# A change to a kernel

A Trainium2 kernel in raw Bass for eight cores. Each change is traced through the code before it is run; then its result is given, and at the end why.

## The inputs

From the reference program:

~~~python
kernel_name = 'mk_sandwich_d1_jaxref_2048_504ff4'
def setup_inputs(seed: int = 0):
    np.random.seed(seed)
    _w = jnp.asarray
    def _L0_attn_setup():
        import jax, jax.numpy as jnp
        import numpy as np
        NUM_HEADS = 16
        def _l2_normalize_complex(z):
            n = jnp.sqrt(jnp.sum(jnp.abs(z) ** 2, axis=-1, keepdims=True))
            return z / n
        key = jax.random.key(seed)
        k1, k2, k3, k4 = jax.random.split(key, 4)
        B, S, D = (4, 4096, 2048)
        scale = 1.0 / np.sqrt(D)
        return {'x': jax.random.normal(k1, (B, S, D), dtype=jnp.float32), 'W_q': jax.random.normal(k2, (D, D), dtype=jnp.float32) * scale, 'W_kv': jax.random.normal(k3, (D, D), dtype=jnp.float32) * scale, 'W_o': jax.random.normal(k4, (D, D), dtype=jnp.float32) * scale}
    _L0_attn_in = _L0_attn_setup()
    def _L0_ffn_setup():
        import jax, jax.numpy as jnp
        import numpy as np
        K = 2
        SCALING = 16.0 / 16.0
        key = jax.random.key(seed)
        ks = jax.random.split(key, 7)
        B, T, D, O, E, R = (2, 4096, 2048, 2048, 8, 16)
        return {'x': jax.random.normal(ks[0], (B, T, D), dtype=jnp.float32), 'W': jax.random.normal(ks[1], (O, D), dtype=jnp.float32) * (1.0 / np.sqrt(D)), 'b': jax.random.normal(ks[2], (O,), dtype=jnp.float32) * 0.02, 'lora_A': jax.random.normal(ks[3], (E, R, D), dtype=jnp.float32) * (1.0 / np.sqrt(D)), 'lora_B': jax.random.normal(ks[4], (E, O, R), dtype=jnp.float32) * 0.02, 'gate_w': jax.random.normal(ks[5], (E, D), dtype=jnp.float32) * 0.02, 'gate_b': jax.random.normal(ks[6], (E,), dtype=jnp.float32) * 0.02}
    _L0_ffn_in = _L0_ffn_setup()
    _d = {
        "L0_attn_x": _L0_attn_in["x"],
        "L0_attn_W_q": _L0_attn_in["W_q"],
        "L0_attn_W_kv": _L0_attn_in["W_kv"],
        "L0_attn_W_o": _L0_attn_in["W_o"],
        "L0_ffn_W": _L0_ffn_in["W"],
        "L0_ffn_b": _L0_ffn_in["b"],
        "L0_ffn_lora_A": _L0_ffn_in["lora_A"],
        "L0_ffn_lora_B": _L0_ffn_in["lora_B"],
        "L0_ffn_gate_w": _L0_ffn_in["gate_w"],
        "L0_ffn_gate_b": _L0_ffn_in["gate_b"],
    }
    _x0 = _d["L0_attn_x"]
    _d["L0_attn_x"] = jax.random.normal(jax.random.fold_in(jax.random.key(seed), 1), (8, 2048, 2048), dtype=_x0.dtype)
    del _x0
    return _d
~~~

## The kernel

This version passes the check below. Parts that the changes do not touch are left out, as marked.

~~~python
import numpy as np
import ml_dtypes
import concourse.bass as bass
import concourse.mybir as mybir
from concourse.bass_utils import run_bass_kernel_spmd
F32 = mybir.dt.float32
BF16 = mybir.dt.bfloat16
AF = mybir.ActivationFunctionType
ALU = mybir.AluOpType
D = 2048
S = 2048
NT = 16
HD = 128
NCH = 16
NSET = 16
EPS = 1e-5
NCORES = 8
BF = ml_dtypes.bfloat16
def _host_consts():
    j = np.arange(HD)
    f = np.arange(64)
    ang = 2.0 * np.pi * (np.outer(f, j) % HD) / HD
    alt = np.where(j % 2 == 0, 1.0, -1.0)
    fwd = np.zeros((HD, HD))
    fwd[:64] = np.cos(ang) / 8.0
    fwd[64:] = -np.sin(ang) / 8.0
    fwd[0] = (1.0 + alt) / 16.0
    fwd[64] = (1.0 - alt) / 16.0
    inv = np.zeros((HD, HD))
    inv[:, :64] = np.cos(ang).T / 128.0
    inv[:, 64:] = -np.sin(ang).T / 128.0
    inv[:, 0] = (1.0 + alt) / 256.0
    inv[:, 64] = (1.0 - alt) / 256.0
    bones = np.zeros((HD, HD))
    bones[:64, :64] = 1.0
    bones[64:, 64:] = 1.0
    sgn = -np.ones((HD, 1), dtype=np.float32)
    sgn[0] = 1.0
    sgn[64] = 1.0
    return dict(phit=np.ascontiguousarray(fwd.T).astype(BF), psi=inv.astype(BF),
                bones=bones.astype(BF), ident=np.eye(HD).astype(BF), sgn=sgn)
def slot_of(s, b):
    return 2 * b + s if s < 2 else 8 + 4 * (s - 2) + b
SLOTS = [(i % 2, i // 2) for i in range(8)] + [(s, b) for s in range(2, NSET) for b in range(4)]
LAST = len(SLOTS) - 1
NPART = [8, 8, 8, 4]
def fold_w_at(s, a):
    if s < 3:
        return 8 * s + 4 * a
    if s < 11:
        return 24 + 16 * (s - 3) + 4 * a
    return 152 + 8 * (s - 11) + 4 * a
def fold_o_at(h):
    return 24 + 16 * (h // 2) + 8 + 4 * (h % 2)
FIRST_FOLDS = [4, 5, 6, 7, 0, 1, 2, 3, 4, 5, 6, 7, 4, 5, 6, 7]
NFOLD = 192
def fold_bank(n):
    return FIRST_FOLDS[n] if n < 16 else 4 + n % 3
def fold_before(n):
    for m in range(n - 1, -1, -1):
        if fold_bank(m) == fold_bank(n):
            return m
    return None
def by_dve(n):
    return n < 24 and n % 2 == 1
def copied_act(n):
    return n // 2 + 1 if n < 24 else n - 11
def copied_dve(n):
    return (n + 1) // 2
def raw_slot_w(s, a):
    return 2 * s + a if s < 2 else a
def raw_count_w(s):
    return 1 if s < 2 else s
def ybank(t, nn):
    return 2 * ((2 * t + nn // 2) % 3) + nn % 2
def fbank(t, nn):
    return 2 * ((2 * (NT + t) + nn // 2) % 3) + nn % 2
def build_nc():
    nc = bass.Bass("TRN2", target_bir_lowering=False,
                   dynamic_dma_scratch_size=16384)
    xt_d = nc.dram_tensor("xt", [4, 128, 8192], F32, kind="ExternalInput")
    x_d = nc.dram_tensor("x", [S, D], F32, kind="ExternalInput")
    wq_d = nc.dram_tensor("wq", [D, D], F32, kind="ExternalInput")
    wkv_d = nc.dram_tensor("wkv", [D, D], F32, kind="ExternalInput")
    wot_d = nc.dram_tensor("wot", [D, D], F32, kind="ExternalInput")
    wt_d = nc.dram_tensor("wt", [D, D], F32, kind="ExternalInput")
    agw_d = nc.dram_tensor("agw", [128, NCH * 136], F32, kind="ExternalInput")
    bbt_d = nc.dram_tensor("bbt", [128, D], F32, kind="ExternalInput")
    bias_d = nc.dram_tensor("bias", [128, D], F32, kind="ExternalInput")
    gb_d = nc.dram_tensor("gb", [128, 8], F32, kind="ExternalInput")
    phit_d = nc.dram_tensor("phit", [HD, HD], BF16, kind="ExternalInput")
    psi_d = nc.dram_tensor("psi", [HD, HD], BF16, kind="ExternalInput")
    bones_d = nc.dram_tensor("bones", [HD, HD], BF16, kind="ExternalInput")
    ident_d = nc.dram_tensor("ident", [HD, HD], BF16, kind="ExternalInput")
    sgn_d = nc.dram_tensor("sgn", [HD, 1], F32, kind="ExternalInput")
    x1s_d = nc.dram_tensor("x1s", [S, D], BF16, kind="Internal")
    wos_d = nc.dram_tensor("wos", [128, 4 * 8192], BF16, kind="Internal")
    out_d = nc.dram_tensor("out", [S, D], F32, kind="ExternalOutput")
    XT = nc.alloc_sbuf_tensor("XT", [128, 32768], BF16)
    VH = nc.alloc_sbuf_tensor("VH", [128, 32768], BF16)
    WK = nc.alloc_sbuf_tensor("WK", [128, 39936], BF16)
    XTF = XT.bitcast(F32)
    WKF = WK.bitcast(F32)
    PHIT = nc.alloc_sbuf_tensor("PHIT", [HD, HD], BF16)
    PSI = nc.alloc_sbuf_tensor("PSI", [HD, HD], BF16)
    BONES = nc.alloc_sbuf_tensor("BONES", [HD, HD], BF16)
    IDENT = nc.alloc_sbuf_tensor("IDENT", [HD, HD], BF16)
    SM = nc.alloc_sbuf_tensor("SM", [128, 144], F32)
    RAW = [WK[:, i * 2048:(i + 1) * 2048] for i in range(4)]
    WF = [WK[:, 8192 + i * 4096:8192 + (i + 1) * 4096] for i in range(3)]
    KT = WK[:, 20480:24576]
    QT = WK[:, 24576:28672]
    KT2 = VH[:, 10 * 2048:12 * 2048]
    KC = WK[:, 28672:32768]
    SQ2 = [WK[:, 32768 + i * 1536:32768 + i * 1536 + 1024] for i in range(2)]
    SQS = [WK[:, 33792 + i * 1536:33792 + i * 1536 + 512] for i in range(2)]
    LNT = [WKF[:, 17920 + i * 512:17920 + (i + 1) * 512] for i in range(2)]
    INV = [WK[:, 37888 + i * 512:37888 + (i + 1) * 512] for i in range(2)]
    T1A = VH[:, 14 * 2048:16 * 2048]
    T1B = WK[:, 0:4096]
    STG = [VH[:, 12 * 2048:13 * 2048], VH[:, 13 * 2048:14 * 2048]]
    AGW = WK[:, 28672:30848]
    BBT = WK[:, 30848:32896]
    X = [WK[:, 32896:34944], WK[:, 34944:36992]]
    XN = WK[:, 36992:39040]
    XAS = [WK[:, 39040 + i * 128:39040 + (i + 1) * 128] for i in range(2)]
    XAST = [WK[:, 39296 + i * 128:39296 + (i + 1) * 128] for i in range(2)]
    BIAS = XTF[:, 2048:4096]
    X1R = [XT[:, 8192 + i * 2048:8192 + (i + 1) * 2048] for i in range(3)]
    Y = [XTF[:, 7168 + i * 2048:7168 + (i + 1) * 2048] for i in range(3)]
    def wchunk(c, lo, hi):
        base = WK if c < 14 else XT
        off = c * 2048 if c < 14 else (c - 14) * 2048
        return base[:, off + lo:off + hi]
    SGN = SM[:, 0:1]
    EPSC = SM[:, 1:2]
    ZERO = SM[:, 2:3]
    SUM = [SM[:, 3 + i:4 + i] for i in range(2)]
    NMEAN = [SM[:, 5 + i:6 + i] for i in range(2)]
    ST = SM[:, 8:32]
    MV = SM[:, 32:34]
    LV = SM[:, 34:35]
    RS = SM[:, 35:36]
    NMR = SM[:, 36:37]
# ... lines 145 to 148 left out
    GBB = SM[:, 72:80]
    LG = SM[:, 80:88]
    M8 = SM[:, 88:96]
    EX = SM[:, 96:104]
    W8 = SM[:, 104:112]
    NM1 = SM[:, 112:113]
    GS = SM[:, 113:114]
    GR = SM[:, 114:115]
    PS = nc.alloc_psum_tensor("PS", [128, 4096], F32)
    PSB = PS.bitcast(BF16)
    def bank(b, lo=0, hi=512):
        return PS[:, b * 512 + lo:b * 512 + hi]
    def spec(s):
        if s == 2:
            return KT2
        return KT if s % 2 == 0 else QT
    def spec_block(s, b):
        return spec(s).rearrange("p (r t) -> p r t", r=2)[:, :, b * 512:(b + 1) * 512]
    def sem(name):
        return nc.alloc_semaphore(name)
    d_phit, d_bones, d_sgn = sem("d_phit"), sem("d_bones"), sem("d_sgn")
    d_psi, d_ident, d_gb = sem("d_psi"), sem("d_ident"), sem("d_gb")
    d_raw = [sem("d_raw%d" % i) for i in range(4)]
    d_xt = [[sem("d_xt%d_%d" % (b, k)) for k in range(NPART[b])] for b in range(4)]
    d_stg = [[sem("d_stg%d%d" % (i, r)) for r in range(2)] for i in range(2)]
    d_wo = [sem("d_wo%d" % i) for i in range(4)]
    d_x = [sem("d_x%d" % i) for i in range(2)]
    d_w = [sem("d_w%d" % i) for i in range(16)]
    d_agw, d_bbt, d_bias = sem("d_agw"), sem("d_bbt"), sem("d_bias")
    d_x1s = [sem("d_x1s%d" % i) for i in range(2)]
    d_x1r = [sem("d_x1r%d" % i) for i in range(3)]
    d_out = [sem("d_out%d" % i) for i in range(3)]
    d_fin = [sem("d_fin%d" % i) for i in range(4)]
    folded = sem("pe_folded")
    projected = sem("pe_projected")
    normed = sem("pe_normed")
    multiplied = sem("pe_multiplied")
    headed = sem("pe_headed")
    turned = sem("pe_turned")
    transposed = sem("pe_transposed")
    fed = sem("pe_fed")
    summed = sem("act_summed")
    copied_a = sem("act_copied")
    evacuated = sem("act_evacuated")
    logged = sem("act_logged")
    inverted = sem("act_inverted")
    rstd_y = sem("act_rstd_y")
    rstd_x = sem("act_rstd_x")
    rstd_f = sem("act_rstd_f")
    exped = sem("act_exped")
    xnt_copied = sem("act_xnt_copied")
    turned_out = sem("act_turned_out")
    shifted = sem("act_shifted")
    eps_set = sem("dve_eps_set")
    centered = sem("dve_centered")
    copied_d = sem("dve_copied")
    squared = sem("dve_squared")
    scaled = sem("dve_scaled")
    scanned = sem("dve_scanned")
    qt_used = sem("dve_qt_used")
    vh_made = sem("dve_vh_made")
    var_y = sem("dve_var_y")
    x1_half = sem("dve_x1_half")
    var_x = sem("dve_var_x")
    xn_made = sem("dve_xn_made")
    maxed = sem("dve_maxed")
    gated = sem("dve_gated")
    added = sem("dve_added")
    var_f = sem("dve_var_f")
    nmr_made = sem("dve_nmr_made")
    finished = sem("dve_finished")
    def gpsimd_program(e):
        def load_w(s, a):
            i = raw_slot_w(s, a)
            if s == 2:
                e.wait_ge(folded, fold_w_at(0, a) + 4)
            elif s > 2:
                e.wait_ge(folded, fold_w_at(s - 1, a) + 4)
            src = wkv_d if s % 2 == 0 else wq_d
            h = 2 * (s // 2) + a
            e.dma_start(RAW[i], src.ap()[h * 128:(h + 1) * 128, :]).then_inc(d_raw[i], 16)
        def load_o(h):
            i = 2 + h % 2
            e.wait_ge(folded, fold_w_at(1, h) + 4 if h < 2 else fold_o_at(h - 2) + 4)
            e.dma_start(RAW[i], wot_d.ap()[h * 128:(h + 1) * 128, :]).then_inc(d_raw[i], 16)
        def load_xt(b):
            w = 8192 // NPART[b]
            for k in range(NPART[b]):
                e.dma_start(XT[:, b * 8192 + k * w:b * 8192 + (k + 1) * w],
                            xt_d.ap()[b, :, k * w:(k + 1) * w]).then_inc(d_xt[b][k], 16)
        for s in range(2):
            for a in range(2):
# ... lines 241 to 256 left out
        e.wait_ge(vh_made, 16)
        e.wait_ge(projected, LAST + 1)
        e.wait_ge(normed, LAST + 1)
        e.wait_ge(inverted, LAST + 1)
        for t in range(2):
            e.dma_start(X[t], x_d.ap()[t * 128:(t + 1) * 128, :]).then_inc(d_x[t], 16)
        for t in range(1, NT):
            if t < 15:
                e.dma_start(wchunk(t - 1, 0, 2048),
                            wt_d.ap()[(t - 1) * 128:t * 128, :]).then_inc(d_w[t - 1], 16)
            if t == 14:
                e.dma_start(AGW, agw_d.ap()).then_inc(d_agw, 16)
            if t == 15:
                e.dma_start(BBT, bbt_d.ap()).then_inc(d_bbt, 16)
                e.wait_ge(multiplied, 4 * 15 + 1)
                for c in (14, 15):
                    e.dma_start(wchunk(c, 0, 2048),
                                wt_d.ap()[c * 128:(c + 1) * 128, :]).then_inc(d_w[c], 16)
            if t + 1 < NT:
                u = t + 1
                e.wait_ge(d_x1s[u % 2], 16 * (u // 2))
                e.wait_ge(xn_made, u - 1)
                e.dma_start(X[u % 2], x_d.ap()[u * 128:(u + 1) * 128, :]).then_inc(d_x[u % 2], 16)
    def sync_program(e):
        e.dma_start(PHIT[:, :], phit_d.ap()).then_inc(d_phit, 16)
        e.dma_start(BONES[:, :], bones_d.ap()).then_inc(d_bones, 16)
        e.wait_ge(d_xt[0][NPART[0] - 1], 16)
        e.dma_start(SGN, sgn_d.ap()).then_inc(d_sgn, 16)
        e.dma_start(PSI[:, :], psi_d.ap()).then_inc(d_psi, 16)
        e.dma_start(IDENT[:, :], ident_d.ap()).then_inc(d_ident, 16)
        e.dma_start(GBB, gb_d.ap()).then_inc(d_gb, 16)
        for h in range(16):
            p, a = h // 2, h % 2
            e.wait_ge(copied_a, copied_act(fold_o_at(h) + 3))
            dst = wos_d.ap().rearrange("q (n c i) -> q n c i", n=4, c=16)
            src = STG[a].rearrange("q (n i) -> q n i", n=4)
            for r in range(2):
                e.dma_start(dst[a * 64:(a + 1) * 64, :, 2 * p + r, :],
                            src[r * 64:(r + 1) * 64]).then_inc(d_stg[a][r], 16)
        for a in range(2):
            for r in range(2):
                e.wait_ge(d_stg[a][r], 16 * 8)
        for nn in range(4):
            e.wait_ge(projected, slot_of(15, nn) + 1)
            e.dma_start(XT[:, nn * 8192:(nn + 1) * 8192],
                        wos_d.ap()[:, nn * 8192:(nn + 1) * 8192]).then_inc(d_wo[nn], 16)
        def load_x1(t):
            e.wait_ge(d_x1s[t % 2], 16 * (t // 2 + 1))
            if t >= 3:
                e.wait_ge(finished, t - 2)
            e.dma_start(X1R[t % 3], x1s_d.ap()[t * 128:(t + 1) * 128, :]).then_inc(d_x1r[t % 3], 16)
        for t in range(NT):
            if t == 15:
                e.wait_ge(multiplied, 4 * 15 + 1)
                e.dma_start(BIAS, bias_d.ap()).then_inc(d_bias, 16)
                e.wait_ge(multiplied, 4 * 15 + 2)
                for k in range(3):
                    load_x1(k)
            e.wait_ge(x1_half, 2 * t + 2)
            e.dma_start(x1s_d.ap()[t * 128:(t + 1) * 128, :], X[t % 2]).then_inc(d_x1s[t % 2], 16)
        for t in range(NT - 1):
            e.wait_ge(finished, t + 1)
            e.dma_start(out_d.ap()[t * 128:(t + 1) * 128, :], Y[t % 3]).then_inc(d_out[t % 3], 16)
            if t + 3 < NT:
                load_x1(t + 3)
        for ch in range(4):
            cs = slice(ch * 512, (ch + 1) * 512)
            e.wait_ge(finished, 16 + ch)
            e.dma_start(out_d.ap()[15 * 128:16 * 128, cs], Y[0][:, cs]).then_inc(d_fin[ch], 16)
        for k in range(3):
            e.wait_ge(d_out[k], 16 * 5)
        for ch in range(4):
            e.wait_ge(d_fin[ch], 16)
    def scalar_program(e):
        def sum_raw(s, a):
            i = raw_slot_w(s, a)
            e.wait_ge(d_raw[i], 16 * raw_count_w(s))
            k = 2 * s + a
            e.activation(RAW[i], RAW[i], AF.Identity, accum_out=SUM[k % 2]).then_inc(summed, 1)
        def copy_w(s, a, g):
            n = fold_w_at(s, a) + g
            e.wait_ge(folded, n + 1)
            if s >= 3 and g == 0:
                e.wait_ge(projected, slot_of(s - 3, 3) + 1)
            src = bank(fold_bank(n)).rearrange("p (c r f) -> p c r f", c=4, r=2)
            dst = WF[s % 3].rearrange("p (c r a f) -> p c r a f", c=16, r=2, a=2)[:, 4 * g:4 * g + 4, :, a, :]
            e.activation(dst, src, AF.Identity).then_inc(copied_a, 1)
        def copy_o(h, nn):
            n = fold_o_at(h) + nn
            e.wait_ge(folded, n + 1)
            if h >= 2 and nn == 0:
                for r in range(2):
                    e.wait_ge(d_stg[h % 2][r], 16 * (h // 2))
            e.activation(STG[h % 2][:, nn * 512:(nn + 1) * 512], bank(fold_bank(n)),
                         AF.Identity).then_inc(copied_a, 1)
        def evacuate(i):
            s, b = SLOTS[i]
            bk = 2 * (i % 2)
            e.wait_ge(projected, i + 1)
            if b == 0 and s >= 4 and s % 2 == 0:
                e.wait_ge(scanned, s // 2)
            if b == 0 and s >= 3 and s % 2 == 1:
                e.wait_ge(qt_used, s // 2)
            e.activation(spec_block(s, b), PS[:, bk * 512:(bk + 2) * 512].rearrange("p (r t) -> p r t", r=2),
                         AF.Identity).then_inc(evacuated, 1)
        def invert(i):
            e.wait_ge(normed, i + 1)
            e.activation(LNT[i % 2], bank(7), AF.Ln).then_inc(logged, 1)
            e.drain()
            if i >= 2:
                e.wait_ge(scaled, i - 1)
            e.activation(INV[i % 2], LNT[i % 2], AF.Exp, scale=-0.5).then_inc(inverted, 1)
# ... lines 369 to 398 left out
        for i, (s, b) in enumerate(SLOTS):
# ... lines 400 to 403 left out
            if b >= 2 and s <= 9:
# ... lines 405 to 411 left out
                copy_o(h, 3)
            elif fold and i == 8:
                copy_w(s + 1, b, 0)
                sum_raw(s + 1, 1)
# ... lines 416 to 418 left out
                copy_w(s + 1, b, 3)
            elif fold:
                copy_w(s + 1, b, 0)
                copy_w(s + 1, b, 1)
# ... lines 423 to 426 left out
                copy_w(s + 1, b, 3)
            else:
                if b == 3 and s + 2 < NSET:
                    sum_raw(s + 2, 0)
                invert(i - 1)
        evacuate(LAST)
        invert(LAST)
        def copy_xnt(t):
            for half in range(2):
                e.wait_ge(transposed, 2 * t + half + 1)
                dst = VH.rearrange("p (c n) -> p c n", c=16)[:, 8 * half:8 * half + 8, t * 128:(t + 1) * 128]
                src = PSB[:, (6 + half) * 1024:(7 + half) * 1024].rearrange("p (c n) -> p c n", c=8)
                e.activation(dst, src, AF.Identity).then_inc(xnt_copied, 1)
        for t in range(NT):
            e.wait_ge(var_y, t + 1)
            e.activation(LV, MV[:, 1:2], AF.Ln, bias=EPSC)
            e.drain()
            e.activation(RS, LV, AF.Exp, scale=-0.5).then_inc(rstd_y, 1)
            e.wait_ge(var_x, t + 1)
            e.activation(LV3, MV3[:, 1:2], AF.Ln, bias=EPSC)
            e.drain()
            e.activation(RS3, LV3, AF.Exp, scale=-0.5).then_inc(rstd_x, 1)
            if t < 15:
                copy_xnt(t)
        def gate(t):
            e.wait_ge(maxed, t + 1)
            e.activation(EX, LG, AF.Exp, bias=NM1).then_inc(exped, 1)
        def turn(t):
            e.wait_ge(turned, t + 1)
            if t >= 2:
                e.wait_ge(fed, 4 * (t - 2) + 4)
            e.activation(XAST[t % 2], PSB[:, 7 * 1024:7 * 1024 + 128], AF.Identity).then_inc(turned_out, 1)
        def rstd(t):
            e.wait_ge(var_f, t + 1)
            e.activation(LV, MV[:, 1:2], AF.Ln, bias=EPSC)
            e.drain()
            e.activation(RS, LV, AF.Exp, scale=-0.5).then_inc(rstd_f, 1)
        gate(0)
        turn(0)
        copy_xnt(15)
        for t in range(NT):
            if t + 1 < NT:
                gate(t + 1)
                turn(t + 1)
            rstd(t)
        e.wait_ge(nmr_made, 1)
        e.wait_ge(d_x1r[0], 16 * 6)
        for ch in range(1, 4):
            cs = slice(ch * 512, (ch + 1) * 512)
            e.activation(X1R[0][:, cs], X1R[0][:, cs], AF.Identity, bias=NMR).then_inc(shifted, 1)
    def vector_program(e):
        def center(s, a):
            i = raw_slot_w(s, a)
            k = 2 * s + a
            e.wait_ge(summed, k + 1)
            e.tensor_scalar_mul(NMEAN[k % 2], SUM[k % 2], -1.0 / D)
            e.drain()
            e.tensor_scalar(RAW[i], RAW[i], NMEAN[k % 2], None, ALU.add).then_inc(centered, 1)
        def copy_w(s, a, g):
            n = fold_w_at(s, a) + g
            e.wait_ge(folded, n + 1)
            src = bank(fold_bank(n)).rearrange("p (c r f) -> p c r f", c=4, r=2)
            dst = WF[s % 3].rearrange("p (c r a f) -> p c r a f", c=16, r=2, a=2)[:, 4 * g:4 * g + 4, :, a, :]
            e.tensor_copy(dst, src).then_inc(copied_d, 1)
        def square(i):
            s, b = SLOTS[i]
            src = spec_block(s, b)
            sq = SQ2[i % 2]
            e.wait_ge(evacuated, i + 1)
            if i >= 2:
                e.wait_ge(normed, i - 1)
            e.tensor_mul(sq.rearrange("p (r t) -> p r t", r=2), src, src)
            e.drain()
            e.tensor_add(SQS[i % 2], sq[:, 0:512], sq[:, 512:1024]).then_inc(squared, 1)
        def normalize(i):
            t = spec_block(*SLOTS[i])
            inv = INV[i % 2][:, None, :].broadcast_to([128, 2, 512])
            e.wait_ge(inverted, i + 1)
            e.tensor_mul(t, t, inv).then_inc(scaled, 1)
            e.drain()
        def scan(p, r):
            part = slice(r * 2048, (r + 1) * 2048)
            op = e.tensor_tensor_scan(KC[:, part], spec(2 * p)[:, part], ZERO.broadcast_to([128, 2048]),
                                      0.0, ALU.add, ALU.add)
            if r == 1:
                op.then_inc(scanned, 1)
                e.drain()
        def product_re(p):
# ... lines 515 to 525 left out
            e.drain()
            e.tensor_add(VH[:, 2 * p * 2048:(2 * p + 1) * 2048], lo, hi).then_inc(vh_made, 1)
            e.drain()
        def product_im(p):
            t1 = T1A if p < 7 else T1B
            lo, hi = t1[:, 0:2048], t1[:, 2048:4096]
            e.tensor_mul(lo, QT[:, 0:2048], KC[:, 2048:4096])
            e.tensor_mul(hi, QT[:, 2048:4096], KC[:, 0:2048]).then_inc(qt_used, 1)
            e.drain()
            e.tensor_add(VH[:, (2 * p + 1) * 2048:(2 * p + 2) * 2048], lo, hi).then_inc(vh_made, 1)
            e.drain()
        e.memset(ZERO, 0.0)
# ... lines 538 to 565 left out
        for i, (s, b) in enumerate(SLOTS):
# ... lines 567 to 586 left out
            elif b == 1:
                product_re(s // 2 - 1)
            elif b == 2:
                product_im(s // 2 - 1)
        square(LAST)
        normalize(LAST - 1)
        normalize(LAST)
        product_re(7)
        product_im(7)
        for t in range(NT):
            x = X[t % 2]
            for nn in range(4):
                e.wait_ge(multiplied, 4 * t + nn + 1)
                e.bn_stats(ST[:, 6 * nn:6 * nn + 6], bank(ybank(t, nn)))
            e.drain()
            e.bn_aggr(MV, ST).then_inc(var_y, 1)
            e.wait_ge(rstd_y, t + 1)
            e.scalar_tensor_tensor(NMR, MV[:, 0:1], -1.0, RS, ALU.mult, ALU.mult)
            e.drain()
            e.wait_ge(d_x[t % 2], 16 * (t // 2 + 1))
            e.tensor_scalar(x, x, NMR, None, ALU.add)
            e.drain()
            for half in range(2):
                b0 = ybank(t, 2 * half)
                hs = slice(half * 1024, (half + 1) * 1024)
                e.scalar_tensor_tensor(x[:, hs], PS[:, b0 * 512:(b0 + 2) * 512], RS, x[:, hs],
                                       ALU.mult, ALU.add).then_inc(x1_half, 1)
            e.drain()
            for ch in range(4):
                e.bn_stats(ST3[:, 6 * ch:6 * ch + 6], x[:, ch * 512:(ch + 1) * 512])
            e.drain()
            e.bn_aggr(MV3, ST3).then_inc(var_x, 1)
            e.wait_ge(rstd_x, t + 1)
            if t >= 1:
                e.wait_ge(transposed, 2 * t)
            e.tensor_scalar(XN, x, MV3[:, 0:1], RS3, ALU.subtract, ALU.mult).then_inc(xn_made, 1)
        def gate(t):
            e.wait_ge(headed, t + 1)
            if t == 0:
                e.wait_ge(d_gb, 16)
            e.tensor_add(LG, bank(6, 128, 136), GBB)
            e.drain()
            e.max(M8, LG)
            e.drain()
            e.tensor_scalar_mul(NM1, M8[:, 0:1], -1.0).then_inc(maxed, 1)
            e.wait_ge(exped, t + 1)
            e.scalar_tensor_tensor(W8, LG, M8[:, 1:2], EX, ALU.is_ge, ALU.mult, accum_out=GS)
            e.drain()
            e.reciprocal(GR, GS)
            e.drain()
            if t >= 2:
                e.wait_ge(turned, t - 1)
            e.scalar_tensor_tensor(XAS[t % 2].rearrange("p (a b) -> p a b", a=8),
                                   bank(6, 0, 128).rearrange("p (a b) -> p a b", a=8), GR,
                                   W8[:, :, None].broadcast_to([128, 8, 16]), ALU.mult,
                                   ALU.mult).then_inc(gated, 1)
        def add_bias(t, half):
            b0 = fbank(t, 2 * half)
            y = Y[t % 3][:, half * 1024:(half + 1) * 1024]
            e.wait_ge(fed, 4 * t + 2 * half + 2)
            if t == 0:
                e.wait_ge(d_bias, 16)
            if t >= 3:
                e.wait_ge(d_out[t % 3], 16 * (t // 3))
            e.tensor_add(y, PS[:, b0 * 512:(b0 + 2) * 512],
                         BIAS[:, half * 1024:(half + 1) * 1024]).then_inc(added, 1)
            e.drain()
            for k in range(2):
                ch = 2 * half + k
                e.bn_stats(ST[:, 6 * ch:6 * ch + 6], y[:, k * 512:(k + 1) * 512])
        def finish(t):
            y, x1 = Y[t % 3], X1R[t % 3]
            e.drain()
            e.bn_aggr(MV, ST).then_inc(var_f, 1)
            e.wait_ge(rstd_f, t + 1)
            e.scalar_tensor_tensor(NMR, MV[:, 0:1], -1.0, RS, ALU.mult, ALU.mult)
            e.drain()
            e.wait_ge(d_x1r[t % 3], 16 * (t // 3 + 1))
            e.tensor_scalar(x1, x1, NMR, None, ALU.add)
            e.drain()
            e.scalar_tensor_tensor(y, y, RS, x1, ALU.mult, ALU.add).then_inc(finished, 1)
# ... lines 668 to 675 left out
        for ch in (2, 3):
            cs = slice(ch * 512, (ch + 1) * 512)
            e.wait_ge(fed, 4 * 15 + ch + 1)
            e.tensor_add(y[:, cs], bank(fbank(15, ch)), BIAS[:, cs])
            e.drain()
# ... lines 681 to 694 left out
    def tensor_program(e):
        def free_fold_bank(n):
            m = fold_before(n)
            if m is None:
                return
            if by_dve(m):
                e.wait_ge(copied_d, copied_dve(m))
            else:
                e.wait_ge(copied_a, copied_act(m))
        def fold_w(s, a, g):
            n = fold_w_at(s, a) + g
            i = raw_slot_w(s, a)
            b = fold_bank(n)
            if g == 0:
                e.wait_ge(centered, 2 * s + a + 1)
            free_fold_bank(n)
            for k in range(4):
                c = 4 * g + k
                op = e.matmul(bank(b, k * 128, (k + 1) * 128), RAW[i][:, c * 128:(c + 1) * 128],
                              PHIT[:, :], start=True, stop=True)
            op.then_inc(folded, 1)
        def fold_o(h, nn):
            n = fold_o_at(h) + nn
            i = 2 + h % 2
            if nn == 0:
                e.wait_ge(d_raw[i], 16 * (2 + h // 2))
            if h == 0 and nn == 0:
                e.wait_ge(d_psi, 16)
            free_fold_bank(n)
            e.matmul(bank(fold_bank(n)), PSI[:, :], RAW[i][:, nn * 512:(nn + 1) * 512],
                     start=True, stop=True).then_inc(folded, 1)
        def spin(b, count):
            for _ in range(count):
                e.matmul(bank(b, 0, 128), PHIT[:, :], PHIT[:, :], start=True, stop=True)
        def project(i, r, c):
            s, b = SLOTS[i]
            op = e.matmul(bank(2 * (i % 2) + r), WF[s % 3][:, c * 256 + r * 128:c * 256 + (r + 1) * 128],
                          XT[:, b * 8192 + c * 512:b * 8192 + (c + 1) * 512],
                          start=(c == 0), stop=(c == NCH - 1))
            if (r, c) == (1, NCH - 1):
                op.then_inc(projected, 1)
        def begin_slot(i):
            s, b = SLOTS[i]
            if b == 0:
                n = fold_w_at(s, 1) + 3
                if by_dve(n):
                    e.wait_ge(copied_a, copied_act(n - 1))
                    e.wait_ge(copied_d, copied_dve(n))
                else:
                    e.wait_ge(copied_a, copied_act(n))
            if i >= 2:
                e.wait_ge(evacuated, i - 1)
        def part(i, k):
            b = SLOTS[i][1]
            m = NCH // NPART[b]
            if k == 0:
                begin_slot(i)
            if i % 2 == 0:
                e.wait_ge(d_xt[b][k], 16)
            for c in range(k * m, (k + 1) * m):
                for r in range(2):
                    project(i, r, c)
        def norm(i):
            e.wait_ge(squared, i + 1)
            if i == 0:
                e.wait_ge(d_bones, 16)
                e.wait_ge(copied_d, copied_dve(15))
            else:
                e.wait_ge(logged, i)
            e.matmul(bank(7), BONES[:, :], SQS[i % 2], start=True, stop=True).then_inc(normed, 1)
        e.wait_ge(d_phit, 16)
        spin(0, 128)
# ... lines 767 to 799 left out
        for i, (s, b) in enumerate(SLOTS):
# ... lines 801 to 803 left out
            fold = b < 2 and s + 1 < NSET
            first, step = (14, 5) if i == 8 else (4, 8)
            for r in range(2):
                for c in range(NCH):
                    project(i, r, c)
                    done = r * NCH + c + 1
                    g = (done - first) // step
                    at_fold = done == first + step * g and 0 <= g < 4
# ... lines 812 to 817 left out
        def multiply(t, nn, chunks):
            bk = ybank(t, nn)
            for c in chunks:
                op = e.matmul(bank(bk), VH[:, c * 2048 + t * 128:c * 2048 + (t + 1) * 128],
                              XT[:, nn * 8192 + c * 512:nn * 8192 + (c + 1) * 512],
                              start=(c == 0), stop=(c == NCH - 1))
            if c == NCH - 1:
                op.then_inc(multiplied, 1)
        def transpose_xn(t):
            e.wait_ge(xn_made, t + 1)
            for half in range(2):
                if t == 15 and half == 0:
                    e.wait_ge(gated, 1)
                elif t == 15:
                    e.wait_ge(turned_out, 1)
                elif t >= 1:
                    e.wait_ge(xnt_copied, 2 * t - 1 + half)
                for k in range(8):
                    c = 8 * half + k
                    op = e.transpose(PSB[:, (6 + half) * 1024 + k * 128:(6 + half) * 1024 + (k + 1) * 128],
                                     XN[:, c * 128:(c + 1) * 128], IDENT[:, :])
                op.then_inc(transposed, 1)
        e.wait_ge(evacuated, LAST)
        e.wait_ge(d_wo[0], 16)
        e.wait_ge(vh_made, 14)
        multiply(0, 0, range(14))
        norm(LAST)
        e.wait_ge(d_wo[1], 16)
        multiply(0, 1, range(14))
        e.wait_ge(evacuated, LAST + 1)
        e.wait_ge(d_wo[2], 16)
        multiply(0, 2, range(14))
# ... lines 850 to 856 left out
        multiply(0, 0, [15])
        for nn in range(1, 4):
            multiply(0, nn, [14, 15])
        for t in range(1, NT):
            for nn in range(4):
                u = 2 * t + nn // 2
                if u >= 3 and nn % 2 == 0:
                    e.wait_ge(x1_half, u - 2)
                if t == 1 and nn == 0:
                    multiply(1, 0, [14, 15])
                else:
                    multiply(t, nn, range(NCH))
            if t == 1:
                e.wait_ge(d_ident, 16)
                e.wait_ge(logged, LAST + 1)
            transpose_xn(t - 1)
        def head(t):
            if t == 0:
                e.wait_ge(d_agw, 16)
                e.wait_ge(xnt_copied, 2 * 15)
            elif t == 1:
                e.wait_ge(xnt_copied, 2 * 16)
            else:
                e.wait_ge(gated, t)
            for c in range(NCH):
                op = e.matmul(bank(6, 0, 136), VH[:, c * 2048 + t * 128:c * 2048 + (t + 1) * 128],
                              AGW[:, c * 136:(c + 1) * 136], start=(c == 0), stop=(c == NCH - 1))
            op.then_inc(headed, 1)
        def turn(t):
            e.wait_ge(gated, t + 1)
            if t >= 2:
                e.wait_ge(turned_out, t)
            e.transpose(PSB[:, 7 * 1024:7 * 1024 + 128], XAS[t % 2], IDENT[:, :]).then_inc(turned, 1)
        def feed(t, nn):
            u = 2 * t + nn // 2
            if nn % 2 == 0:
                if u < 3:
                    e.wait_ge(x1_half, 30 + u)
                else:
                    e.wait_ge(added, u - 2)
            for c in range(NCH):
                if t == 0 and nn == 0:
                    e.wait_ge(d_w[c], 16)
                e.matmul(bank(fbank(t, nn)), VH[:, c * 2048 + t * 128:c * 2048 + (t + 1) * 128],
                         wchunk(c, nn * 512, (nn + 1) * 512), start=(c == 0), stop=False)
        def feed_low(t, nn):
            if nn == 0:
                e.wait_ge(turned_out, t + 1)
            if t == 0 and nn == 0:
                e.wait_ge(d_bbt, 16)
            e.matmul(bank(fbank(t, nn)), XAST[t % 2], BBT[:, nn * 512:(nn + 1) * 512],
                     start=False, stop=True).then_inc(fed, 1)
        e.wait_ge(xnt_copied, 2)
        feed(0, 0)
        feed(0, 1)
        head(0)
        feed(0, 2)
        turn(0)
        feed(0, 3)
        transpose_xn(15)
        feed(1, 0)
        for nn in range(4):
            feed_low(0, nn)
        head(1)
        feed(1, 1)
        turn(1)
# ... lines 923 to 925 left out
        for nn in (2, 3):
            feed(1, nn)
            feed_low(1, nn)
        turn(2)
        for t in range(2, NT):
            for nn in range(4):
                feed(t, nn)
                feed_low(t, nn)
                if nn == 1 and t + 1 < NT:
                    head(t + 1)
            if t + 1 < NT:
                turn(t + 1)
    with nc.Block("main") as blk:
        @blk.sync
        def _(e):
            sync_program(e)
        @blk.gpsimd
        def _(e):
            gpsimd_program(e)
        @blk.scalar
        def _(e):
            scalar_program(e)
        @blk.vector
        def _(e):
            vector_program(e)
        @blk.tensor
        def _(e):
            tensor_program(e)
    return nc
_cached = {}
def _get_nc():
    if "nc" not in _cached:
        _cached["nc"] = build_nc()
    return _cached["nc"]
def make_in_maps(inputs):
    cs = _host_consts()
    W_q = np.asarray(inputs["L0_attn_W_q"], dtype=np.float32)
    W_kv = np.asarray(inputs["L0_attn_W_kv"], dtype=np.float32)
    W_o = np.asarray(inputs["L0_attn_W_o"], dtype=np.float32)
    W = np.asarray(inputs["L0_ffn_W"], dtype=np.float32)
    b = np.asarray(inputs["L0_ffn_b"], dtype=np.float32)
    lA = np.asarray(inputs["L0_ffn_lora_A"], dtype=np.float32)
    lB = np.asarray(inputs["L0_ffn_lora_B"], dtype=np.float32)
    gw = np.asarray(inputs["L0_ffn_gate_w"], dtype=np.float32)
    gb = np.asarray(inputs["L0_ffn_gate_b"], dtype=np.float32)
    x = np.asarray(inputs["L0_attn_x"], dtype=np.float32)
    wot = np.ascontiguousarray(W_o.T)
    wt = np.ascontiguousarray(W.T)
    A_allT = lA.reshape(128, D).T
    comb = np.concatenate([A_allT.reshape(NCH, 128, 128),
                           gw.T.reshape(NCH, 128, 8)], axis=2)
    agw = np.ascontiguousarray(comb.transpose(1, 0, 2)).reshape(128, NCH * 136)
    bbt = np.ascontiguousarray(lB.transpose(0, 2, 1)).reshape(128, D)
    bias = np.ascontiguousarray(np.broadcast_to(b[None, :], (128, D)))
    gbb = np.ascontiguousarray(np.broadcast_to(gb[None, :], (128, 8)))
    shared = dict(wq=np.ascontiguousarray(W_q), wkv=np.ascontiguousarray(W_kv),
                  wot=wot, wt=wt, agw=agw, bbt=bbt, bias=bias, gb=gbb, **cs)
    in_maps = []
    for core in range(NCORES):
        m = dict(shared)
        m["x"] = np.ascontiguousarray(x[core])
        m["xt"] = np.ascontiguousarray(
            x[core].reshape(4, 512, NCH, 128).transpose(0, 3, 2, 1)).reshape(4, 128, 8192)
        in_maps.append(m)
    return in_maps
def kernel(**inputs):
    nc = _get_nc()
    in_maps = make_in_maps(inputs)
    res = run_bass_kernel_spmd(nc, in_maps, core_ids=list(range(NCORES)))
    out = np.stack([np.asarray(r["out"], dtype=np.float32)
                    for r in res.results], axis=0)
    return out
~~~

## The check

Each version is built for the chip and then run in the instruction-level simulator with its race detector on. The run must end, and the outputs must be finite and agree with the reference within bounds. A version can fail by a data race, a semaphore race, a deadlock, NaN or inf, wrong values, a read of memory that it has not written, or a refusal by the build. The simulator fills memory that was never written with NaN and refuses most reads of bytes that still belong to an earlier tile.

## Change 1, to the kernel above

~~~diff
--- before.py
+++ after.py
@@ -72,9 +72,9 @@
 def raw_count_w(s):
     return 1 if s < 2 else s
 def ybank(t, nn):
+    return 2 * ((2 * t + nn // 2) % 4) + nn % 2
+def fbank(t, nn):
     return 2 * ((2 * t + nn // 2) % 3) + nn % 2
-def fbank(t, nn):
-    return 2 * ((2 * (NT + t) + nn // 2) % 3) + nn % 2
 def build_nc():
     nc = bass.Bass("TRN2", target_bir_lowering=False,
                    dynamic_dma_scratch_size=16384)
@@ -94,6 +94,7 @@
     ident_d = nc.dram_tensor("ident", [HD, HD], BF16, kind="ExternalInput")
     sgn_d = nc.dram_tensor("sgn", [HD, 1], F32, kind="ExternalInput")
     x1s_d = nc.dram_tensor("x1s", [S, D], BF16, kind="Internal")
+    xns_d = nc.dram_tensor("xns", [NT, 128, D], BF16, kind="Internal")
     wos_d = nc.dram_tensor("wos", [128, 4 * 8192], BF16, kind="Internal")
     out_d = nc.dram_tensor("out", [S, D], F32, kind="ExternalOutput")
     XT = nc.alloc_sbuf_tensor("XT", [128, 32768], BF16)
@@ -123,11 +124,23 @@
     BBT = WK[:, 30848:32896]
     X = [WK[:, 32896:34944], WK[:, 34944:36992]]
     XN = WK[:, 36992:39040]
+    XB = [WK[:, 28672:30720], WK[:, 30848:32896]]
     XAS = [WK[:, 39040 + i * 128:39040 + (i + 1) * 128] for i in range(2)]
     XAST = [WK[:, 39296 + i * 128:39296 + (i + 1) * 128] for i in range(2)]
     BIAS = XTF[:, 2048:4096]
     X1R = [XT[:, 8192 + i * 2048:8192 + (i + 1) * 2048] for i in range(3)]
     Y = [XTF[:, 7168 + i * 2048:7168 + (i + 1) * 2048] for i in range(3)]
+    def xb_index(t):
+        return t - 13 if t >= 14 else t % 2
+    def xb_uses(t):
+        return 0 if t == 15 else 7 if t == 14 else t // 2
+    def xblocks(t):
+        return (XB + [X[0]])[xb_index(t)]
+    def xn_rows(t):
+        k, g = t % 4, t // 4
+        return VH.rearrange("p (c n) -> p c n", c=16)[:, 4 * k:4 * k + 4, g * 512:(g + 1) * 512]
+    def xn(t, c):
+        return xn_rows(t)[:, :, c * 32:(c + 1) * 32]
     def wchunk(c, lo, hi):
         base = WK if c < 14 else XT
         off = c * 2048 if c < 14 else (c - 14) * 2048
@@ -177,6 +190,8 @@
     d_agw, d_bbt, d_bias = sem("d_agw"), sem("d_bbt"), sem("d_bias")
     d_x1s = [sem("d_x1s%d" % i) for i in range(2)]
     d_x1r = [sem("d_x1r%d" % i) for i in range(3)]
+    d_xns = [sem("d_xns%d" % i) for i in range(3)]
+    d_xn = [sem("d_xn%d" % i) for i in range(4)]
     d_out = [sem("d_out%d" % i) for i in range(3)]
     d_fin = [sem("d_fin%d" % i) for i in range(4)]
     folded = sem("pe_folded")
@@ -185,7 +200,6 @@
     multiplied = sem("pe_multiplied")
     headed = sem("pe_headed")
     turned = sem("pe_turned")
-    transposed = sem("pe_transposed")
     fed = sem("pe_fed")
     summed = sem("act_summed")
     copied_a = sem("act_copied")
@@ -196,7 +210,6 @@
     rstd_x = sem("act_rstd_x")
     rstd_f = sem("act_rstd_f")
     exped = sem("act_exped")
-    xnt_copied = sem("act_xnt_copied")
     turned_out = sem("act_turned_out")
     shifted = sem("act_shifted")
     eps_set = sem("dve_eps_set")
@@ -211,6 +224,7 @@
     x1_half = sem("dve_x1_half")
     var_x = sem("dve_var_x")
     xn_made = sem("dve_xn_made")
+    turned_x = sem("dve_turned_x")
     maxed = sem("dve_maxed")
     gated = sem("dve_gated")
     added = sem("dve_added")
@@ -265,13 +279,15 @@
                 e.dma_start(wchunk(t - 1, 0, 2048),
                             wt_d.ap()[(t - 1) * 128:t * 128, :]).then_inc(d_w[t - 1], 16)
             if t == 14:
+                e.wait_ge(d_xns[0], 64 * 7)
                 e.dma_start(AGW, agw_d.ap()).then_inc(d_agw, 16)
             if t == 15:
-                e.dma_start(BBT, bbt_d.ap()).then_inc(d_bbt, 16)
                 e.wait_ge(multiplied, 4 * 15 + 1)
                 for c in (14, 15):
                     e.dma_start(wchunk(c, 0, 2048),
                                 wt_d.ap()[c * 128:(c + 1) * 128, :]).then_inc(d_w[c], 16)
+                e.wait_ge(d_xns[1], 64 * 8)
+                e.dma_start(BBT, bbt_d.ap()).then_inc(d_bbt, 16)
             if t + 1 < NT:
                 u = t + 1
                 e.wait_ge(d_x1s[u % 2], 16 * (u // 2))
@@ -300,6 +316,19 @@
             e.wait_ge(projected, slot_of(15, nn) + 1)
             e.dma_start(XT[:, nn * 8192:(nn + 1) * 8192],
                         wos_d.ap()[:, nn * 8192:(nn + 1) * 8192]).then_inc(d_wo[nn], 16)
+        def store_xn(t):
+            e.wait_ge(turned_x, t + 1)
+            for a in range(4):
+                e.dma_start(xns_d.ap()[t].rearrange("(q i) (a n) -> a i q n", q=4, a=4)[a],
+                            xblocks(t).rearrange("p (q n) -> p q n", q=4)[32 * a:32 * a + 32]).then_inc(d_xns[xb_index(t)], 16)
+        def load_xn(g):
+            e.wait_ge(multiplied, 4 * (4 * g + 3) + 4)
+            e.wait_ge(d_xns[0], 64 * min(2 * g + 2, 7))
+            e.wait_ge(d_xns[1], 64 * (2 * g + 2))
+            if g == 3:
+                e.wait_ge(d_xns[2], 64)
+            for t in range(4 * g, 4 * g + 4):
+                e.dma_start(xn_rows(t), xns_d.ap()[t].rearrange("p (a n) -> p a n", a=4)).then_inc(d_xn[g], 16)
         def load_x1(t):
             e.wait_ge(d_x1s[t % 2], 16 * (t // 2 + 1))
             if t >= 3:
@@ -314,6 +343,10 @@
                     load_x1(k)
             e.wait_ge(x1_half, 2 * t + 2)
             e.dma_start(x1s_d.ap()[t * 128:(t + 1) * 128, :], X[t % 2]).then_inc(d_x1s[t % 2], 16)
+            store_xn(t)
+            if t in (4, 8, 12):
+                load_xn(t // 4 - 1)
+        load_xn(3)
         for t in range(NT - 1):
             e.wait_ge(finished, t + 1)
             e.dma_start(out_d.ap()[t * 128:(t + 1) * 128, :], Y[t % 3]).then_inc(d_out[t % 3], 16)
@@ -431,12 +464,6 @@
                 invert(i - 1)
         evacuate(LAST)
         invert(LAST)
-        def copy_xnt(t):
-            for half in range(2):
-                e.wait_ge(transposed, 2 * t + half + 1)
-                dst = VH.rearrange("p (c n) -> p c n", c=16)[:, 8 * half:8 * half + 8, t * 128:(t + 1) * 128]
-                src = PSB[:, (6 + half) * 1024:(7 + half) * 1024].rearrange("p (c n) -> p c n", c=8)
-                e.activation(dst, src, AF.Identity).then_inc(xnt_copied, 1)
         for t in range(NT):
             e.wait_ge(var_y, t + 1)
             e.activation(LV, MV[:, 1:2], AF.Ln, bias=EPSC)
@@ -446,8 +473,6 @@
             e.activation(LV3, MV3[:, 1:2], AF.Ln, bias=EPSC)
             e.drain()
             e.activation(RS3, LV3, AF.Exp, scale=-0.5).then_inc(rstd_x, 1)
-            if t < 15:
-                copy_xnt(t)
         def gate(t):
             e.wait_ge(maxed, t + 1)
             e.activation(EX, LG, AF.Exp, bias=NM1).then_inc(exped, 1)
@@ -463,7 +488,6 @@
             e.activation(RS, LV, AF.Exp, scale=-0.5).then_inc(rstd_f, 1)
         gate(0)
         turn(0)
-        copy_xnt(15)
         for t in range(NT):
             if t + 1 < NT:
                 gate(t + 1)
@@ -617,9 +641,13 @@
             e.drain()
             e.bn_aggr(MV3, ST3).then_inc(var_x, 1)
             e.wait_ge(rstd_x, t + 1)
-            if t >= 1:
-                e.wait_ge(transposed, 2 * t)
             e.tensor_scalar(XN, x, MV3[:, 0:1], RS3, ALU.subtract, ALU.mult).then_inc(xn_made, 1)
+            if t == 15:
+                e.wait_ge(d_x1s[0], 16 * 8)
+            elif t >= 2:
+                e.wait_ge(d_xns[xb_index(t)], 64 * xb_uses(t))
+            e.drain()
+            e.transpose(xblocks(t), XN).then_inc(turned_x, 1)
         def gate(t):
             e.wait_ge(headed, t + 1)
             if t == 0:
@@ -823,20 +851,6 @@
                               start=(c == 0), stop=(c == NCH - 1))
             if c == NCH - 1:
                 op.then_inc(multiplied, 1)
-        def transpose_xn(t):
-            e.wait_ge(xn_made, t + 1)
-            for half in range(2):
-                if t == 15 and half == 0:
-                    e.wait_ge(gated, 1)
-                elif t == 15:
-                    e.wait_ge(turned_out, 1)
-                elif t >= 1:
-                    e.wait_ge(xnt_copied, 2 * t - 1 + half)
-                for k in range(8):
-                    c = 8 * half + k
-                    op = e.transpose(PSB[:, (6 + half) * 1024 + k * 128:(6 + half) * 1024 + (k + 1) * 128],
-                                     XN[:, c * 128:(c + 1) * 128], IDENT[:, :])
-                op.then_inc(transposed, 1)
         e.wait_ge(evacuated, LAST)
         e.wait_ge(d_wo[0], 16)
         e.wait_ge(vh_made, 14)
@@ -860,30 +874,30 @@
         for t in range(1, NT):
             for nn in range(4):
                 u = 2 * t + nn // 2
-                if u >= 3 and nn % 2 == 0:
-                    e.wait_ge(x1_half, u - 2)
+                if u >= 4 and nn % 2 == 0:
+                    e.wait_ge(x1_half, u - 3)
                 if t == 1 and nn == 0:
                     multiply(1, 0, [14, 15])
                 else:
                     multiply(t, nn, range(NCH))
-            if t == 1:
-                e.wait_ge(d_ident, 16)
-                e.wait_ge(logged, LAST + 1)
-            transpose_xn(t - 1)
+                if t == 1 and nn == 1:
+                    e.wait_ge(logged, LAST + 1)
         def head(t):
             if t == 0:
                 e.wait_ge(d_agw, 16)
-                e.wait_ge(xnt_copied, 2 * 15)
-            elif t == 1:
-                e.wait_ge(xnt_copied, 2 * 16)
+                e.wait_ge(x1_half, 32)
             else:
                 e.wait_ge(gated, t)
+            if t % 4 == 0:
+                e.wait_ge(d_xn[t // 4], 64)
             for c in range(NCH):
-                op = e.matmul(bank(6, 0, 136), VH[:, c * 2048 + t * 128:c * 2048 + (t + 1) * 128],
+                op = e.matmul(bank(6, 0, 136), xn(t, c),
                               AGW[:, c * 136:(c + 1) * 136], start=(c == 0), stop=(c == NCH - 1))
             op.then_inc(headed, 1)
         def turn(t):
             e.wait_ge(gated, t + 1)
+            if t == 0:
+                e.wait_ge(d_ident, 16)
             if t >= 2:
                 e.wait_ge(turned_out, t)
             e.transpose(PSB[:, 7 * 1024:7 * 1024 + 128], XAS[t % 2], IDENT[:, :]).then_inc(turned, 1)
@@ -891,13 +905,13 @@
             u = 2 * t + nn // 2
             if nn % 2 == 0:
                 if u < 3:
-                    e.wait_ge(x1_half, 30 + u)
+                    e.wait_ge(x1_half, 29 + u)
                 else:
                     e.wait_ge(added, u - 2)
             for c in range(NCH):
                 if t == 0 and nn == 0:
                     e.wait_ge(d_w[c], 16)
-                e.matmul(bank(fbank(t, nn)), VH[:, c * 2048 + t * 128:c * 2048 + (t + 1) * 128],
+                e.matmul(bank(fbank(t, nn)), xn(t, c),
                          wchunk(c, nn * 512, (nn + 1) * 512), start=(c == 0), stop=False)
         def feed_low(t, nn):
             if nn == 0:
@@ -906,14 +920,13 @@
                 e.wait_ge(d_bbt, 16)
             e.matmul(bank(fbank(t, nn)), XAST[t % 2], BBT[:, nn * 512:(nn + 1) * 512],
                      start=False, stop=True).then_inc(fed, 1)
-        e.wait_ge(xnt_copied, 2)
+        e.wait_ge(d_xn[0], 64)
         feed(0, 0)
         feed(0, 1)
         head(0)
         feed(0, 2)
         turn(0)
         feed(0, 3)
-        transpose_xn(15)
         feed(1, 0)
         for nn in range(4):
             feed_low(0, nn)
@@ -957,6 +970,8 @@
     if "nc" not in _cached:
         _cached["nc"] = build_nc()
     return _cached["nc"]
+def by_blocks(w):
+    return w.reshape(4, 16, 32, -1).transpose(1, 0, 2, 3).reshape(D, -1)
 def make_in_maps(inputs):
     cs = _host_consts()
     W_q = np.asarray(inputs["L0_attn_W_q"], dtype=np.float32)
@@ -970,10 +985,10 @@
     gb = np.asarray(inputs["L0_ffn_gate_b"], dtype=np.float32)
     x = np.asarray(inputs["L0_attn_x"], dtype=np.float32)
     wot = np.ascontiguousarray(W_o.T)
-    wt = np.ascontiguousarray(W.T)
+    wt = np.ascontiguousarray(by_blocks(W.T))
     A_allT = lA.reshape(128, D).T
-    comb = np.concatenate([A_allT.reshape(NCH, 128, 128),
-                           gw.T.reshape(NCH, 128, 8)], axis=2)
+    comb = np.concatenate([by_blocks(A_allT).reshape(NCH, 128, 128),
+                           by_blocks(gw.T).reshape(NCH, 128, 8)], axis=2)
     agw = np.ascontiguousarray(comb.transpose(1, 0, 2)).reshape(128, NCH * 136)
     bbt = np.ascontiguousarray(lB.transpose(0, 2, 1)).reshape(128, D)
     bias = np.ascontiguousarray(np.broadcast_to(b[None, :], (128, D)))
~~~

### Trace

1. Hunks in order.
 - `ybank` now has period 4 over 8 banks; `fbank` is `2*((2t+nn//2)%3)+nn%2`.
 - New DRAM `xns_d` [16,128,2048] BF16.
 - `XB` = WK 28672:30720 and 30848:32896, with helpers `xb_index`, `xb_uses`, `xblocks`, `xn_rows`, `xn`.
 - Semaphores `d_xns[3]`, `d_xn[4]` and `turned_x` arrive; `transposed` and `xnt_copied` go.
 - gpsimd: AGW waits on `d_xns[0]`; BBT moves after chunks 14/15 and a `d_xns[1]` wait.
 - sync: `store_xn`, `load_xn`.
 - scalar: `copy_xnt` removed. vector: DVE transpose of XN. tensor: `transpose_xn` removed, bank waits shifted, lhsT becomes `xn(t, c)`.
 - host: `by_blocks` permutes the rows of wt and agw.

2. Values. The DVE transposes 32×32 blocks. Write p=32a+i (token) and column n=32m+j. Then XB[32a+j, 32m+i] = XN[32a+i, 32m+j], so a partition holds a feature j. `store_xn` takes XB rows 32a.., with free dim split q=4, n=512. The destination `"(q i) (a n) -> a i q n"` puts XB[32a+i', 512q+n] at xns row 32q+i', column 512a+n. Row 32q+j then holds features 512q+32m+j, with column 512a+32m+i.

3. `load_xn` views xns as `p (a n)`: row p, a, n=512, into `xn_rows(t)`: VH chunk 4k+a, columns g*512..+512. `xn(t,c)` takes [:, 4 chunks, c*32:(c+1)*32], so m=c. Its column index is (a,i), which is token 32a+i, and its partition 32q+j is feature 512q+32c+j. `by_blocks` reshapes rows to (4 q, 16 m, 32 j) and transposes to (m,q,j), so chunk c, partition 32q+j is feature 512q+32c+j. This matches. `wt` rows c*128.. and `agw` both use it; bbt is indexed by expert and rank, so it needs no permutation.

4. Operand legality. `xn(t,c)` is [128,4,32] as stationary operand, steps 2048 and 1: the partition is dim 0 and 128 columns result. Fast Weight Load asks for a constant column step, a speed matter only. DMA store: source [32,4,512], partition in dim 0; destination DRAM. Load: destination [128,4,512]. The DVE transpose is bf16 in and out, both starting at partition 0. The Trainium skill's VectorE page gives 32×32 blocks into SBUF, which is the reading used in step 2.

5. XB bytes. XB[0] = 28672:30720 lies in AGW's 28672:30848 and in old KC 28672:32768; XB[1] = BBT exactly. Chunks c<14 reach 14*2048=28672, so no overlap. KC is read by `product_re` on DVE, before the tile loop on that same queue, and `vh_made` plus drains end `product_im(7)`. The lines of `product_re` are partly left out, but KC's last printed reader is `product_im`, followed by drains. XB[0] is free on first use.

6. XB reuse. `xb_index`: t=14 gives 1, t=15 gives 2, otherwise t%2. So XB[0] serves t=0,2,..,12 (7 uses), XB[1] serves 1,3,..,13 and 14 (8 uses), and X[0] serves t=15. Each store adds 4×16=64. At t=2 the wait is 64*1 on index 0; at t=13, 64*6; at t=14, `xb_uses` = 7 gives 64*7, after t=13's store. For t=15: X[0] last held x of t=14 (u=14 even), stored by x1s on `d_x1s[0]`, 8 stores for t=0,2..14, so `16*8` closes. Is X[0] reloaded? u=16 is never loaded. The readers of X[0] at t=14 on DVE after x1_half are the bn_stats and the `tensor_scalar` into XN; `d_x1s[0]`=128 alone follows only x1_half.

7. Do those DVE reads of X[0] at t=14 precede the transpose's write? They are earlier on the same queue, with many drains in t=15 between. Closed.

8. XN write after read: at t+1 `tensor_scalar(XN,...)` overwrites XN, read by the transpose of t. The drain after bn_stats and others at t+1 stand between. The read after write inside one tile: `e.drain()` before `e.transpose`. At t=1 and 0 no d_xns wait, but the drain is there.

9. X buffer reload: gpsimd waits `d_x1s[u%2]` ≥ 16*(u//2) and `xn_made` ≥ u-1. For u=2: xn_made 1, x1s store 1. Unchanged. gpsimd at t=14 waits `d_xns[0] >= 448`, which needs the store of t=12; before that X[13] was loaded at t=12's pass. At pass 14 X[15] comes after the wait; tile 12 depends on nothing after. At pass t=15, `multiplied >= 61` comes first; X[15] was issued at pass 14. `d_xns[1] >= 512` needs store 14. No cycle.

10. The AGW bytes 28672:30848 end in 128 columns beyond XB[0]; all of XB[0]'s readers, the stores, are done at 448. The AGW load follows. BBT follows 512 on `d_xns[1]`. Semaphore thresholds on shared d_xns: four DMAs of 16, 64 a group; each next group is issued only after `turned_x`, which waits for the previous 64*use. At t=2: d_xns[0]≥64 before the transpose, so groups do not mix; the threshold 64*k is met only by full groups. For index 1 at t=14: 448 first, then 512. Sound.

11. `d_xn[g]`: four loads of 16, waited at 64. Sound. `d_xns[0]` in `load_xn`: g=0 min(2,7)=2 (t=0,2), g=1 4, g=2 6 (t≤10), g=3 min(8,7)=7. `d_xns[1]`: g=0 2 (t=1,3), g=3 8 includes 14. `d_xns[2]` 64 for t=15. All required DRAM rows have landed.

12. Is a wait with a value overtaken a semaphore race? For `load_xn(0)`, issued after `store_xn(4)`, d_xns[0]≥128 may meet increments 129..192 from the group of t=4. The wait reaches 128 only after groups 0 and 2 complete, as group 4 was issued after `turned_x` 5, whose transpose waited `d_xns[0] >= 128`. Ordered.

13. VH overwrite. `xn_rows(t)` of group g occupies tokens g*512..+512 in all chunks. The VH columns read by `multiply(t)` are t*128..; group g covers tiles 4g..4g+3. `load_xn(g)` waits `multiplied >= 4*(4g+3)+4`, the end of tile 4g+3. At g=0 it is 16. But `multiply(1,0,range(14))` or similar sits early and only helps. KT2, T1A, STG in VH are also earlier, consumed before vh_made. Closed. After `vh_made` 16, VH writers other than DMA are gone.

14. Deadlock on sync: after t=4 `load_xn(0)` waits `multiplied 16`, already implied by x1_half 10. At t=15, `multiplied 61`, BIAS load, `multiplied 62`, three `load_x1`, then `x1_half 32`. `load_x1(k)` waits old stores. Fine. `load_xn(3)` waits multiplied 64, after x1_half. Fine. PE multiplies of tile 15 need x1_half up to u=31: wait 28, met by tile 13. No cycle.

15. BIAS and X1R in XT: BIAS = XTF 2048:4096, i.e. XT 4096:8192, nn=0, free at 61. wchunk 14/15 are XT 0:4096, free at 61. X1R is XT 8192:14336, nn=1, free at 62. Y begins XT 14336 and spans nn=1..3; its first write follows `fed`, after all multiplies on PE. Unchanged.

16. Banks. ybank t=0: nn 0..3 in 0,1,2,3; t=1 in 4..7; t=2 in 0..3. Wait: u≥4 requires x1_half ≥ u-3, that is, halves 0..u-4 done, and bank pair u%4 was used by u-4. Half u-4 being done also follows bn_stats. Correct. Halves u=2 (banks 4,5) and u=3 (6,7) have no wait at t=1. The spectrum phase used banks 0..3 for projection, 4..6 for folds and 7 for norm.

17. Is bank 7 clear before `multiply(1,3)`? `e.wait_ge(logged, LAST + 1)` stands after nn==1 of t=1, before nn=2, covering the last Ln read. Banks 4–6: the folds' readers are copies earlier waited by `begin_slot` and sync's STG; the last fold_o copies feed d_stg, and multiply needs d_wo. Bank 6 is guarded by `begin_slot` at s=15, b=0, before and after: it waits for the copy of fold n=191, the last one there. The part of lines 850 to 856 is left out; `multiply(1, 0, [14, 15])` shows that tile 1 chunk 0 was begun there, in ybank(1,0)=4 both before and after. Banks 0–1 at t=0 start after `evacuated, LAST`; slot LAST=63 uses bank 2,3. Good.

18. Does the omitted region write elsewhere, such as spin into a bank? `spin(b, count)` with an unseen bank in 850–856 or 923–925 could matter; those lines are left out and nothing is assumed.

19. Feed phase. fbank(0,0)=0,1, u=0, wait x1_half 29: halves 0..28 done. Banks 0,1 were used by u%4==0, last u=28. Good. u=1: banks 2,3, last u=29, wait 30. u=2: banks 4,5, last u=30, wait 31. Banks 6,7: u=31; `head(0)` in bank 6 waits x1_half 32. turn in bank 7 follows gated 1. u≥3 waits added u-2: half u-3. Good; fbank u=31 at t=15 is 31%3=1 and the tail uses fbank(15,ch), consistent.

20. Deadlock in feed: `feed(0,0)` waits `d_w[c]` for 0..15, and d_xn[0]. Chunks 14,15 after multiplied 61, available. `head(0)` waits d_agw, and x1_half 32. Order `feed(0,2)` after head: fine. `d_xn[1]` is waited by head only at t%4==0; yet is `feed(4)` behind head(4)? Head(t+1) is issued at nn==1 of t, so head(4) precedes feed(4). d_xn[3] waited by head(12). For t=0, feed waits d_xn[0] first. Heads 1..3 follow on the same queue.

21. ACT: `gate(0)`, `turn(0)` follow the tile loop; LV/RS reuse between ACT and DVE keeps rstd_y/var_y. Removing `copy_xnt` removes ACT's wait on PE, and LV3/RS3: written after var_x t+1, RS3 read by DVE's XN op of t before bn_aggr at t+1 — ordered. MV read by ACT before DVE rewrites: rstd_y waited. Removed DVE wait `transposed` guarded XN against PE, which no longer reads it.

22. Removed PE order: PE's `head` previously waited for xnt_copied at t=0 and t=1; now x1_half 32 at t=0 and gated at t=1. XAS at 39040 and XN end at 39040: disjoint. `d_ident` now in turn(0), before the first IDENT use there; no other printed user. XT/`X[0]` at t=15: XAS lie outside.

23. X[0] also needs the x1 loads of SBUF→DRAM: done. wchunk(13) ends at 28672, X at 32896. The gpsimd d_w loads over WK 0:28672: T1B at WK 0:4096 is guarded by vh_made 16; XB[0] is separate.

24. DRAM ordering: store to xns rows for each a is disjoint by columns a*512..; read waits as in step 11. PSUM with DVE: none for the transpose.

25. DVE: does the transpose wait for XB's bytes against earlier WK users SQ2, INV (32768 on)? XB[1] ends at 32896, and SQ2[0] begins at 32768: overlap of 128 columns. SQ2[0] is written and read by DVE (`square`), drained long before, and SQS begins at 33792, outside. X[0] at 32896 is guarded by normed. Closed.

26. Weighing. No fault is found. The riskiest access is `load_xn(0)` writing VH while tiles 4 onward multiply; `e.wait_ge(multiplied, 4 * (4 * g + 3) + 4)` and the disjoint columns g*512 close it. Next is the block layout, matched in step 3. The remaining doubt lies in DVE transpose semantics over [128,2048] and in the unseen lines. The forecast is that it passes.

Verdict before the run: it passes the check (chance of passing: 77 in 100).

### Result

The version was refused by the build.

~~~text
AssertionError: matmul: the stationary operand (lhsT) lowers to [[32768, 128], [2048, 4], [1, 32]], which must be a [K, M] pattern with exactly one free dimension (got 3 dims including the partition dim); slice or rearrange lhsT so its free dims merge (the compiler back end: "RHS AP can only have one free dimension")
  line 964, in build_nc: @blk.tensor
  line 966, in _: tensor_program(e)
  line 924, in tensor_program: feed(0, 0)
  line 914, in feed: e.matmul(bank(fbank(t, nn)), xn(t, c),
~~~

## Trying a fix

The message prints the lhsT of the first `feed(0, 0)` matmul as [[32768, 128], [2048, 4], [1, 32]]: 128 partitions, then two free dimensions where one is allowed. They come from change 1's `xn(t, c)`: it takes 32 columns from each of four VH slots 2048 apart, and 4 steps of 2048 cannot merge with 32 steps of 1. Trace step 4 saw these steps and wrongly called them only a speed matter. `head` passes the same operand. One repair puts the 128 tokens of a chunk at one constant step inside the freed 512-column slots. The store can do this: xns column 128m+32a+i makes them adjacent after the unchanged load. Numbering rows 4j+q instead of 32q+j lets q and m merge, so each store keeps three dimensions; `by_blocks` must then order rows (m, j, q).

~~~diff
--- before.py
+++ after.py
@@ -141,5 +141,6 @@
         return VH.rearrange("p (c n) -> p c n", c=16)[:, 4 * k:4 * k + 4, g * 512:(g + 1) * 512]
     def xn(t, c):
-        return xn_rows(t)[:, :, c * 32:(c + 1) * 32]
+        at = (4 * (t % 4) + c // 4) * 2048 + (t // 4) * 512 + (c % 4) * 128
+        return VH[:, at:at + 128]
     def wchunk(c, lo, hi):
         base = WK if c < 14 else XT
@@ -320,6 +321,7 @@
             e.wait_ge(turned_x, t + 1)
             for a in range(4):
-                e.dma_start(xns_d.ap()[t].rearrange("(q i) (a n) -> a i q n", q=4, a=4)[a],
-                            xblocks(t).rearrange("p (q n) -> p q n", q=4)[32 * a:32 * a + 32]).then_inc(d_xns[xb_index(t)], 16)
+                rows = xns_d.ap()[t].rearrange("(j q) n -> j (q n)", q=4)
+                e.dma_start(rows.rearrange("j (u a i) -> a j u i", a=4, i=32)[a],
+                            xblocks(t).rearrange("p (u i) -> p u i", i=32)[32 * a:32 * a + 32]).then_inc(d_xns[xb_index(t)], 16)
         def load_xn(g):
             e.wait_ge(multiplied, 4 * (4 * g + 3) + 4)
@@ -972,5 +974,5 @@
     return _cached["nc"]
 def by_blocks(w):
-    return w.reshape(4, 16, 32, -1).transpose(1, 0, 2, 3).reshape(D, -1)
+    return w.reshape(4, 16, 32, -1).transpose(1, 2, 0, 3).reshape(D, -1)
 def make_in_maps(inputs):
     cs = _host_consts()
~~~

Every `xn(t, c)` is now 128 adjacent columns. XB[32a+j, 512q+32m+i] reaches xns row 4j+q, column 128m+32a+i; the load keeps that order, and `by_blocks` gives chunk c, partition 4j+q, the same feature. Four stores a tile remain, so the thresholds of 64 hold. New risks are the merge of q and n in the DRAM view and stores in runs of 32 elements. The DVE transpose over [128, 2048], which the refusal hid, is the larger doubt. Passing is likelier than not. Chance of passing: 74 in 100.

The patched version passed the check.

The run confirms the one-dimension slice and that the store, load and host order agree, with the DVE transpose as step 2 reads it; nothing was run on a chip. The patch cures the fault. It keeps the four stores per tile, the grouped loads and every wait, and gives up the 512-column contiguous runs of the xns stores for runs of 32. No run tested the three edits one by one.

## Why change 1 failed

The deciding rule, exactly one free dimension for lhsT, comes from the build's message. Before the change the lhsT of each `matmul` call in the printed lines met it: slices of `VH`, `RAW[i]` and `WF[s % 3]`, and the whole of `PHIT`, `PSI`, `BONES` and `XAST[t % 2]`, all have one run of columns per partition.

On a chip. The build refuses this version, so no program exists and nothing reaches a chip.

The trace in hindsight. Step 4 went wrong. It wrote the right shape, "[128,4,32] as stationary operand, steps 2048 and 1", and closed it with "a speed matter only". It assumed that a two-dimensional column pattern is legal because the count comes to 128; no line or page cited gave that.

Steps 16 and 17 are also incomplete: they give the projections banks 0 to 3 and the folds banks 4 to 6, yet `FIRST_FOLDS` uses banks 0 to 7 for the first sixteen folds. That does not affect this result. Step 26 carries the error of step 4 on: its "No fault is found" is false, and the doubts that it lists leave the operand shape out. The data layout of steps 2 and 3 agrees with the printed indices, but the build stopped before it counted. The patched version uses another layout, built on the same reading of the DVE transpose in step 2, and its pass bears that reading out.

To carry over. When a change re-addresses a matmul's stationary operand through a strided or blocked view, lower it to step and count pairs by hand and check that the free dimensions merge into one (outer step equal to inner step times inner count).
